# A change to a kernel

A Trainium2 kernel in raw Bass. Each change is traced through the code before it is run; then its result is given, and at the end why.

## The inputs

From the reference program:

~~~python
kernel_name = 'mk_recurrent_d1_jaxref_r4_ee35cf'
_drawn_inputs = setup_inputs
def setup_inputs(seed: int=0):
    np.random.seed(seed)
    _w = jnp.asarray
    def _L0_attn_setup():
        import jax, jax.numpy as jnp
        import numpy as np
        N_HEADS = 16
        ROPE_BASE = 10000.0
        def _rope(x):
            B, L, H, Dh = x.shape
            half = Dh // 2
            inv_freq = 1.0 / ROPE_BASE ** (jnp.arange(0, half, dtype=jnp.float32) / half)
            ang = jnp.arange(L, dtype=jnp.float32)[:, None] * inv_freq[None, :]
            cos = jnp.concatenate([jnp.cos(ang), jnp.cos(ang)], axis=-1).astype(x.dtype)
            sin = jnp.concatenate([jnp.sin(ang), jnp.sin(ang)], axis=-1).astype(x.dtype)
            cos = cos[None, :, None, :]
            sin = sin[None, :, None, :]
            x1, x2 = (x[..., :half], x[..., half:])
            rot = jnp.concatenate([-x2, x1], axis=-1)
            return x * cos + rot * sin
        key = jax.random.key(seed)
        k1, k2, k3 = jax.random.split(key, 3)
        B, L, D = (2, 512, 256)
        x = jax.random.normal(k1, (B, L, D), dtype=jnp.float32)
        w_qkv = jax.random.normal(k2, (3 * D, D), dtype=jnp.float32) * D ** (-0.5)
        w_out = jax.random.normal(k3, (D, D), dtype=jnp.float32) * D ** (-0.5)
        return {'x': x, 'w_qkv': w_qkv, 'w_out': w_out}
    _L0_attn_in = _L0_attn_setup()
    def _L0_ffn_setup():
        import jax, jax.numpy as jnp
        import numpy as np
        B, S, H, E, D = (4, 1024, 256, 8, 64)
        key = jax.random.key(seed)
        k0, k1, k2, k3, k4 = jax.random.split(key, 5)
        scale_h = 1.0 / np.sqrt(H)
        scale_d = 1.0 / np.sqrt(D)
        return {'x': jax.random.normal(k0, (B, S, H), dtype=jnp.float32), 'gate_w': jax.random.normal(k1, (E, H), dtype=jnp.float32) * scale_h, 'wg': jax.random.normal(k2, (E, H, D), dtype=jnp.float32) * scale_h, 'wu': jax.random.normal(k3, (E, H, D), dtype=jnp.float32) * scale_h, 'wd': jax.random.normal(k4, (E, D, H), dtype=jnp.float32) * scale_d}
    _L0_ffn_in = _L0_ffn_setup()
    _d = {'L0_attn_x': _L0_attn_in['x'], 'L0_attn_w_qkv': _L0_attn_in['w_qkv'], 'L0_attn_w_out': _L0_attn_in['w_out'], 'L0_ffn_gate_w': _L0_ffn_in['gate_w'], 'L0_ffn_wg': _L0_ffn_in['wg'], 'L0_ffn_wu': _L0_ffn_in['wu'], 'L0_ffn_wd': _L0_ffn_in['wd']}
    _x0 = _d['L0_attn_x']
    _d['L0_attn_x'] = jax.random.normal(jax.random.fold_in(jax.random.key(seed), 1), (2, 2048, 256), dtype=_x0.dtype)
    del _x0
    return _d
def setup_inputs(seed=0):
    import zlib
    import numpy as np
    out = dict(_drawn_inputs(seed))
    spreads = {}
    factors = {}
    for name, (base, spread) in spreads.items():
        noise = np.random.default_rng([zlib.crc32(name.encode()), seed]).standard_normal(out[name].shape)
        drawn = base * np.exp(spread * noise) if base else spread * noise
        out[name] = jnp.asarray(drawn.astype(out[name].dtype))
    for name, factor in factors.items():
        out[name] = (out[name] * factor).astype(out[name].dtype)
    return out
~~~

## The kernel

This version passes the check below. Parts that the changes do not touch are left out, as marked.

~~~python
import concourse.bass as bass
from concourse import mybir
from contextlib import ExitStack
def layer_kernel(nc, x_in, w_in, wout_in, wg_in, wu_in, wd_in, rope_in, ident_in, rank_in, out):
    F32, BF16, F32R = mybir.dt.float32, mybir.dt.bfloat16, mybir.dt.float32r
    ALU, ACT, AX = mybir.AluOpType, mybir.ActivationFunctionType, mybir.AxisListType
    B, L, D = 2, 2048, 256
    H, DH = 16, 16
    E, DE = 8, 64
    P = 128
    NT = B * L // P
    GT = 4
    NG = NT // GT
    W = GT * P
    KC = D // P
    KB = L // P
    XCUT = (0, GT, 2 * GT, 4 * GT, NT)
    LAG = 2
    EARLY = KB + 4
    NF = NT + E - 1
    ZR = 3
    FG = 3
    XR = 3
    SC = 14
    FB = 2
    QK = 2 * D
    VG = D + E
    NPART = 2
    KR = 3 * DH
    KS = KR + NPART
    ABASE = 64
    HM = 2 * KC
    NM = NPART * HM
    NH = B * H
    QT = L // W
    SCALE = DH ** -0.5
    EPS = 1e-5
    NC = B * KC
    NR = 4
    CP = NH // 2 // NC
    LOADS = 4
    CUTS = 4
    NBB = 3
    PVB = 3
    AB = 4
    AHEAD = KB + 5
    x_v = x_in.rearrange("b (t p) d -> p (b t) d", p=P)
    out_v = out.rearrange("b (t p) d -> p (b t) d", p=P)
    ctx = ExitStack()
    with ctx:
        def sb(name, shape, dt=F32):
            return ctx.enter_context(nc.sbuf_tensor(name, shape, dt))
        def sem(name):
            return ctx.enter_context(nc.semaphore(name))
        parts_d = nc.dram_tensor("parts_d", (NPART, 2, B * D, L), F32, kind="Internal").ap()
        onum_d = nc.dram_tensor("onum_d", (B * D, L), F32, kind="Internal").ap()
        orec_d = nc.dram_tensor("orec_d", (NH, L), F32, kind="Internal").ap()
        xs_d = nc.dram_tensor("xs_d", (NF * P, D), F32, kind="Internal").ap()
        ys_d = nc.dram_tensor("ys_d", (NF * P, D), F32, kind="Internal").ap()
        x_sb = sb("x_sb", [P, NT, D])
        v_sb = sb("v_sb", [P, NT, D])
        gate = sb("gate", [P, NT, D])
        rope = sb("rope", [P, NT, 3 * DH // 2])
        ident = sb("ident", [P, P])
        before_b = sb("before_b", [P, P], BF16)
        ones_b = sb("ones_b", [P, P], BF16)
        rank = sb("rank", [P, E])
        mean = sb("mean", [P, NT])
        rstd = sb("rstd", [P, NT])
        qs = [sb(f"qs{i}", [P, L]) for i in range(2)]
        ks = [sb(f"ks{i}", [P, L]) for i in range(2)]
        ARENA = 18800
        arena = sb("arena", [P, ARENA])
        at = [0]
        def cut(shape, dt=F32):
            n = 1
            for s in shape:
                n *= s
            words = n * (2 if dt == BF16 else 4) // 4
            flat = arena[:, at[0]:at[0] + words]
            at[0] += words
            assert at[0] <= ARENA
            if dt == BF16:
                flat = flat.bitcast(BF16)
            if len(shape) == 1:
                return flat
            names = "abcd"[:len(shape)]
            return flat.rearrange(f"p ({' '.join(names)}) -> p {' '.join(names)}", **dict(zip(names, shape)))
        w_sb = cut([KC, QK + VG])
        xnT = [cut([KC, W]) for _ in range(2)]
        qk_s = [cut([QK]) for _ in range(GT)]
        setup_at = at[0]
        stats = cut([NT, 6])
        tmp = cut([4, NT])
        at[0] = setup_at
        ra = [cut([QK]) for _ in range(2)]
        rb = [cut([QK]) for _ in range(2)]
        rq = [cut([QK]) for _ in range(2)]
        logits = cut([NT, E])
        GROUPS_END = at[0]
        at[0] = 0
        onum = cut([NC, L])
        orec = cut([L])
        HEADS_AT = at[0]
        assert HEADS_AT >= GROUPS_END
        at[0] = 0
# ... lines 107 to 116 left out
        at[0] = HEADS_AT
# ... lines 118 to 126 left out
        after_prob, at[0] = at[0], res_at
        res = [cut([2, D]) for _ in range(NR)]
        assert at[0] <= after_prob
        at[0] = after_prob
# ... lines 131 to 134 left out
        after_zeros, at[0] = at[0], zeros_at
# ... lines 136 to 143 left out
        at[0] = after_zeros
# ... lines 145 to 153 left out
        ps = ctx.enter_context(nc.psum_tensor("ps", [P, 8, 512], F32))
        def bank_b(i):
            return ps[:, i, :].bitcast(BF16)
        x_loaded = [sem(f"x_loaded{i}") for i in range(len(XCUT) - 1)]
        first_loaded = sem("first_loaded")
        weights_loaded = sem("weights_loaded")
        stats_done = sem("stats_done")
        dve_step = sem("dve_step")
        var_ready = sem("var_ready")
        std_ready = sem("std_ready")
        centered = sem("centered")
        xn_ready = sem("xn_ready")
        xt_done = sem("xt_done")
        xt_out = sem("xt_out")
        qkv_done = sem("qkv_done")
        qkv_out = sem("qkv_out")
        rotated = sem("rotated")
# ... lines 171 to 201 left out
        first_ones = sem("first_ones")
# ... lines 203 to 224 left out
        PSTORES = 16 * NPART * 2
        NW = 2
        NP = NH // 2
        BUSES = [[len(range((i - s) % NBB, KB * QT, NBB)) for i in range(NBB)] for s in range(2)]
        PAIR_BUSES = [BUSES[0][i] + BUSES[1][i] for i in range(NBB)]
        NB2 = KB // 2
        ENDT = KB // 2
        SETUP_STEPS = 14
        from_one = [*pv_done, *exp_done, *o_out, *o_stored, *a_reduced, *spread_in, *rec_stored]
        counters_set = sem("counters_set")
        def past(n):
            return n + 1
        def b_bank(s, kb, c):
            return (kb * QT + c + s) % NBB
        def b_before(pi, s, kb, c):
            bank = b_bank(s, kb, c)
            return pi * PAIR_BUSES[bank] + (s * BUSES[0][bank] + (kb * QT + c) // NBB)
        block = ctx.enter_context(nc.Block())
        def stack_loads(eng, head, qstack, kstack, base, done):
            rows = bass.ds(head * DH, DH)
            eng.dma_start(qstack[base:base + 2 * DH, :],
                          parts_d[0, 0, rows, :].unsqueeze(0).to_broadcast([2, DH, L])).then_inc(done, 16)
            eng.dma_start(qstack[base + 2 * DH:base + 3 * DH, :], parts_d[1, 0, rows, :]).then_inc(done, 16)
            eng.dma_start(kstack[base:base + 2 * DH, :], parts_d[:, 1, rows, :]).then_inc(done, 16)
            eng.dma_start(kstack[base + 2 * DH:base + 3 * DH, :], parts_d[0, 1, rows, :]).then_inc(done, 16)
        @block.sync
        def _(sp):
            for i, (lo, hi) in enumerate(zip(XCUT, XCUT[1:])):
                sp.dma_start(x_sb[:, lo:hi, :], x_v[:, lo:hi, :]).then_inc(x_loaded[i], 16)
            sp.wait_ge(counters_set, 1)
            def clear_rows(i):
                sp.wait_ge(pads_zeroed, 1)
                sp.dma_start(xs_d[i * ZR * P:(i + 1) * ZR * P, :].rearrange("(p z) d -> p z d", z=ZR),
                             zeros).then_inc(rows_zeroed, 16)
            for p in range(NT // 2):
                b, t = divmod(p, KB // 2)
                sp.wait_ge(pt_out, 2 * p + 2)
                for m in range(NPART * 2):
                    a, qk = divmod(m, 2)
                    sp.dma_start(parts_d[a, qk, b * D:(b + 1) * D, t * 2 * P:(t + 1) * 2 * P].rearrange(
                        "(c p) t -> p c t", p=P),
                        pst[p % 2][:, m * KC:(m + 1) * KC, :]).then_inc(parts_stored[p % 2], 16)
                if p == NT // 4 - 1:
                    for i in range(2):
                        sp.wait_ge(parts_stored[i], PSTORES * NT // 8)
                    sp.wait_ge(first_ones, 2)
                    stack_loads(sp, 0, qs[0], ks[0], ABASE, a_loaded[0])
                if p == NT // 4:
                    stack_loads(sp, 0, qs[0], ks[0], 0, loaded[0])
                if p == NT // 4 + 1:
                    stack_loads(sp, 1, qs[1], ks[1], ABASE, a_loaded[1])
                if p == NT // 4 + 2:
                    stack_loads(sp, 1, qs[1], ks[1], 0, loaded[1])
                if p < NF // ZR:
                    clear_rows(p)
            def load_a(head, s):
                stack_loads(sp, head, qs[s], ks[s], ABASE, a_loaded[s])
            def load(head, s):
                stack_loads(sp, head, qs[s], ks[s], 0, loaded[s])
            def shift(head, s):
                sp.wait_ge(mrow_ready, head + 1)
                for q in range(4):
                    sp.dma_start(qs[s][KR:KS, :].rearrange("a (t q i) -> a t q i", q=4, i=32)[:, :, q, :],
                                 mrow[32 * q:32 * (q + 1), :]).then_inc(shift_loaded[s], 16)
            def store_sums(head, s, pi):
                sp.wait_ge(o_out[s], past(pi + 1))
                sp.wait_ge(rec_stored[s], past(pi * 16))
                sp.dma_start(spread[s], osb[s][0:P:32, :]).then_inc(spread_in[s], 16)
                for c in range(QT):
                    sp.dma_start(onum_d[bass.ds(head * DH, DH), c * W:(c + 1) * W],
                                 osb[s][32 * c + 1:32 * c + 1 + DH, :]).then_inc(o_stored[s], 16)
            def store_inverse(head, s, pi):
                sp.wait_ge(rec_ready[s], pi + 1 + s)
                sp.dma_start(orec_d[bass.ds(head, 1), :].rearrange("h (c t) -> (h c) t", t=L // P),
                             spread[s]).then_inc(rec_stored[s], 16)
            def load_chunk(m, p0, p1):
                rows = slice(p0 * 2 * DH, p1 * 2 * DH)
                heads = slice((m * CP + p0) * 2, (m * CP + p1) * 2)
                if m:
                    sp.wait_ge(chunk_weighed, m)
                for s in range(2):
                    sp.wait_ge(o_stored[s], past(16 * QT * (m * CP + p1)))
                sp.dma_start(onum[rows, m, :], onum_d[m * P + rows.start:m * P + rows.stop, :]).then_inc(chunk_loaded, 16)
                for s in range(2):
                    sp.wait_ge(rec_stored[s], past(16 * (m * CP + p1)))
                src = orec_d[heads, :].unsqueeze(1).to_broadcast([(p1 - p0) * 2, DH, L])
                sp.dma_start(orec[rows, :], src).then_inc(chunk_loaded, 16)
            shift(0, 0)
            for i in range(2):
# ... lines 314 to 316 left out
            def load_sorted(g):
                if g >= XR:
                    sp.wait_ge(xs_turned, (g - XR + 1) * FG)
                sp.dma_start(xs[g % XR], xs_d[g * FG * P:(g + 1) * FG * P, :].rearrange(
                    "(z p) d -> p z d", p=P)).then_inc(xs_loaded[g % XR], 16)
            def store_sorted(g):
                sp.wait_ge(y_out, (g + 1) * FG)
                sp.dma_start(ys_d[g * FG * P:(g + 1) * FG * P, :].rearrange("(z p) d -> p z d", p=P),
                             ysb[g % XR]).then_inc(y_stored[g % XR], 16)
            def load_experts():
                sp.wait_ge(won_ready, 1)
                for k in range(KC):
                    for i, src in enumerate((wg_in, wu_in)):
                        sp.dma_start(wgu[:, k, :, i * DE:(i + 1) * DE],
                                     src[:, k, :].rearrange("p (e f) -> p e f", f=DE)).then_inc(expert_weights, 16)
                for i in range(2):
                    sp.dma_start(wd2[0:DE, :, :].rearrange("p (c i) d -> p c i d", i=2)[:, :, i, :],
                                 wd_in[i * DE:(i + 1) * DE, :, :]).then_inc(expert_weights, 16)
            def experts():
                sp.wait_ge(rows_sorted, 16 * NT)
                for g in range(XR):
                    load_sorted(g)
                for g in range(NF // FG):
                    if XR <= g + XR - 1 < NF // FG:
                        load_sorted(g + XR - 1)
                    store_sorted(g)
# ... lines 343 to 362 left out
            for m in range(NC):
# ... lines 364 to 366 left out
                if m == 0:
                    for i in range(XR):
                        sp.wait_ge(y_stored[i], 16 * len(range(i, NF // FG, XR)))
                if not peeled:
                    load_chunk(m, 0, CP)
# ... lines 372 to 376 left out
        def _(act):
            for dst, src in ((ident[:], ident_in), (w_sb, w_in)):
                act.dma_start(dst, src).then_inc(first_loaded, 16)
            for dst, src in ((rope[:], rope_in), (rank[:], rank_in)):
                act.dma_start(dst, src).then_inc(weights_loaded, 16)
            act.dma_start(wo_sb, wout_in).then_inc(wo_loaded, 16)
            act.wait_ge(counters_set, 1)
            act.wait_ge(var_ready, 1)
            nc.scalar.activation(tmp[:, 3, 0:GT], tmp[:, 2, 0:GT], ACT.Sqrt).then_inc(std_ready, 1)
            def xt_copy(n, i):
                act.wait_ge(xt_done, n * 2 + (i + 1))
                if n > 1:
                    act.wait_ge(qkv_done, (n - 1) * GT)
                nc.scalar.copy(xnT[n % 2][:, :, i * 2 * P:(i + 1) * 2 * P],
                               ps[:, 4, :].rearrange("p (k t) -> p k t", k=KC)).then_inc(xt_out, 1)
            def qkv_copy(t):
                o = 2 * (t % 2)
                act.wait_ge(qkv_done, t + 1)
                if t >= GT:
                    act.wait_ge(rotated, t - GT + 1)
                nc.scalar.copy(qk_s[t % GT], ps[:, o, :])
                nc.scalar.copy(v_sb[:, t:t + 1, :], ps[:, o + 1, 0:D].unsqueeze(1))
                nc.scalar.copy(logits[:, t, :], ps[:, o + 1, D:VG]).then_inc(qkv_out, 1)
            def high_part(t):
                p, half = divmod(t, 2)
                act.wait_ge(pt_done, t + 1)
                if p >= 2 and half == 0:
                    act.wait_ge(parts_stored[p % 2], p // 2 * PSTORES)
                nc.scalar.copy(pst[p % 2][:, 0:HM, half * P:(half + 1) * P].bitcast(F32R),
                               ps[:, 5, :].rearrange("p (m t) -> p m t", m=HM)).then_inc(hi_out, 1)
            xt_copy(0, 0)
            xt_copy(0, 1)
            act.wait_ge(var_ready, 2)
            nc.scalar.activation(tmp[:, 3, GT:NT], tmp[:, 2, GT:NT], ACT.Sqrt).then_inc(std_ready, 1)
            for t in range(NT):
                n, j = divmod(t, GT)
                qkv_copy(t)
                if j < 2 and n + 1 < NG:
                    xt_copy(n + 1, j)
                if t >= LAG:
                    high_part(t - LAG)
            for t in range(NT - LAG, NT):
                high_part(t)
            act.wait_ge(counts_done, 1)
            nc.scalar.copy(counts, ps[:, 0, 0:2 * E]).then_inc(counts_out, 1)
            for i in range(2):
                act.wait_ge(parts_stored[i], PSTORES * NT // 4)
            def turned_out(i):
                act.wait_ge(xs_turned, i + 1)
                nc.scalar.copy(xsT[i % 2], ps[:, AB, 0:D].rearrange("p (k t) -> p k t", k=KC)).then_inc(xs_out, 1)
            def experts():
                turned_out(0)
                for i in range(NF + 2):
                    if i < NF:
                        act.wait_ge(hid_done, i + 1)
                        if i >= 2:
                            act.wait_ge(inter_ready, i - 1)
                        nc.scalar.activation(hr[i % 2], ps[:, AB + 1, 0:DE], ACT.Relu).then_inc(relu_done, 1)
                    if i + 1 < NF:
                        turned_out(i + 1)
                    if i >= 2:
                        act.wait_ge(y_done, i - 1)
                        g, z = divmod(i - 2, FG)
                        if g >= XR and z == 0:
                            act.wait_ge(y_stored[g % XR], g // XR * 16)
                        nc.scalar.activation(ysb[g % XR][:, z, :], ps[:, AB + 3, 0:D], ACT.Silu).then_inc(y_out, 1)
                act.wait_ge(xs_out, NF)
                nc.scalar.activation(xsT[0][:, 0, 0:1], xsT[0][:, 0, 0:1], ACT.Exp)
            def sums_out(s, pi):
                act.wait_ge(pv_done[1], past(pi * KB + (s + 1) * NB2))
                act.wait_ge(spread_in[s], past(pi * 16))
                act.wait_ge(o_stored[s], past(pi * (16 * QT)))
                nc.scalar.copy(osb[s], ps[:, PVB, :]).then_inc(o_out[s], 1)
            def exps(pi, s, first):
                for kb in range(KB):
                    act.wait_ge(pv_done[kb % 2], past(pi * KB + (s * NB2 + kb // 2)))
                    for c in range(QT):
                        bank = b_bank(s, kb, c)
                        act.wait_ge(scored[bank], b_before(pi, s, kb, c) + 1)
                        nc.scalar.activation(prob[kb % 2][:, c * W:(c + 1) * W], ps[:, bank, :], ACT.Exp,
                                             scale=SCALE).then_inc(exp_done[bank], 1)
                        if kb == 0 and c == 2 and not first:
                            sums_out(1 - s, pi - 1 + s)
# ... lines 460 to 469 left out
            for b in range(B):
                for i in range(ENDT):
                    n = b * ENDT + i
                    act.wait_ge(res_ready[n % NR], n // NR + 1)
                    act.dma_start(out_v[:, 2 * n:2 * n + 2, :], res[n % NR]).then_inc(res_stored[n % NR], 16)
            for i in range(NR):
                act.wait_ge(res_stored[i], 16 * B * ENDT // NR)
        @block.vector
        def _(dve):
            base, count = [0], [0]
            def link(ins, wait=True):
                count[0] += 1
                ins.then_inc(dve_step, 1)
                if wait:
                    dve.wait_ge(dve_step, base[0] + count[0])
            def moments(k, pieces):
                ts = slice(XCUT[pieces[0]], XCUT[pieces[-1] + 1])
                for i in pieces:
                    dve.wait_ge(x_loaded[i], 16)
                    for t in range(XCUT[i], XCUT[i + 1]):
                        nc.vector.bn_stats(stats[:, t, :], x_sb[:, t, :]).then_inc(stats_done, 1)
                dve.wait_ge(stats_done, ts.stop)
                link(nc.vector.tensor_tensor(mean[:, ts], stats[:, ts, 1], stats[:, ts, 4], ALU.add))
                link(nc.vector.tensor_scalar(mean[:, ts], mean[:, ts], 0.5, None, ALU.mult))
                link(nc.vector.tensor_tensor(tmp[:, 0, ts], stats[:, ts, 1], stats[:, ts, 4], ALU.subtract))
                link(nc.vector.tensor_tensor(tmp[:, 0, ts], tmp[:, 0, ts], tmp[:, 0, ts], ALU.mult))
                link(nc.vector.tensor_tensor(tmp[:, 1, ts], stats[:, ts, 2], stats[:, ts, 5], ALU.add))
                link(nc.vector.tensor_scalar(tmp[:, 1, ts], tmp[:, 1, ts], 1.0 / D, EPS, ALU.mult, ALU.add))
                nc.vector.scalar_tensor_tensor(out=tmp[:, 2, ts], in0=tmp[:, 0, ts], scalar=0.25, in1=tmp[:, 1, ts],
                                               op0=ALU.mult, op1=ALU.add).then_inc(var_ready, 1)
                dve.wait_ge(std_ready, k + 1)
                link(nc.vector.reciprocal(rstd[:, ts], tmp[:, 3, ts]))
            dve.wait_ge(counters_set, 1)
            for i in range(2):
                nc.vector.memset(ks[i][32:64, :], -1.0).then_inc(first_ones, 1)
            dve.wait_ge(first_loaded, 16 * 2)
            moments(0, (0,))
            for j in range(GT):
                ins = nc.vector.tensor_scalar(gate[:, j, :], x_sb[:, j, :], mean[:, j:j + 1], rstd[:, j:j + 1],
                                              ALU.subtract, ALU.mult)
            ins.then_inc(xn_ready, 1)
            moments(1, (1, 2, 3))
            dve.wait_ge(weights_loaded, 16 * NW)
            def rotate(t):
                tab = rope[:, t:t + 1, :]
                hd = DH // 2
                dve.wait_ge(qkv_out, t + 1)
                q2 = qk_s[t % GT].rearrange("p (h d) -> p h d", d=hd)
                q4 = qk_s[t % GT].rearrange("p (h a d) -> p h a d", a=2, d=hd)
                u4 = ra[t % 2].rearrange("p (h d) -> p h d", d=hd)
                b4 = rb[t % 2].rearrange("p (h a d) -> p h a d", a=2, d=hd)
                if t >= 2:
                    dve.wait_ge(rope_done, t - 1)
                nc.vector.tensor_tensor(u4, q2, tab[:, :, 0:hd].to_broadcast([P, 2 * QK // DH, hd]), ALU.mult)
                nc.vector.tensor_tensor(b4[:, :, 0, :], q4[:, :, 1, :],
                                        tab[:, :, 2 * hd:3 * hd].to_broadcast([P, QK // DH, hd]), ALU.mult)
                nc.vector.tensor_tensor(b4[:, :, 1, :], q4[:, :, 0, :],
                                        tab[:, :, hd:2 * hd].to_broadcast([P, QK // DH, hd]), ALU.mult).then_inc(rotated, 1)
            def low_part(t):
                dve.wait_ge(hi_out, t + 1)
                p, half = divmod(t, 2)
                here = slice(half * P, (half + 1) * P)
                nc.vector.tensor_tensor(pst[p % 2][:, HM:NM, here].bitcast(F32R),
                                        ps[:, 5, :].rearrange("p (m t) -> p m t", m=HM),
                                        pst[p % 2][:, 0:HM, here], ALU.subtract).then_inc(pt_out, 1)
            def reduce_early(t, u):
                dve.wait_ge(a_scored[u], t + 1)
                nc.vector.tensor_reduce(most[0][:, t, u:u + 1], ps[:, 6:8, :], AX.XY, ALU.max).then_inc(a_reduced[u], 1)
            assert count[0] == SETUP_STEPS
            for t in range(NT):
                if t >= EARLY:
                    reduce_early(t - EARLY, 0)
                rotate(t)
                if t >= EARLY:
                    reduce_early(t - EARLY, 1)
                if t >= LAG:
                    low_part(t - LAG)
            for t in range(NT - LAG, NT):
                low_part(t)
            nc.vector.memset(spread[1], 1.0)
            def reduce(t, head_slot, tile, u):
                dve.wait_ge(a_scored[u], t + 1)
                nc.vector.tensor_reduce(most[head_slot][:, tile, u:u + 1], ps[:, AB + 2 * u:AB + 2 + 2 * u, :], AX.XY,
                                        ALU.max).then_inc(a_reduced[u], 1)
            def cut_maxima(k, head, head_slot, slot_before=None, uses=None):
                if k == 0:
                    for u in range(2):
                        dve.wait_ge(a_reduced[u], past(head * KB + KB))
                    link(nc.vector.tensor_reduce(best_m, most[head_slot], AX.X, ALU.max), wait=False)
                else:
                    dve.wait_ge(dve_step, base[0] + count[0])
                if k == 1:
                    link(nc.vector.tensor_copy(mpart[:, 0:KB].bitcast(F32R), best_m), wait=False)
# ... lines 563 to 569 left out
            routed = [0]
            def route(ins):
                routed[0] += 1
                ins.then_inc(route_step, 1)
                dve.wait_ge(route_step, routed[0])
            def choose():
                full = [P, NT, E]
                dve.wait_ge(rows_zeroed, 16 * (NF // ZR))
                route(nc.vector.tensor_reduce(best_l, logits, AX.X, ALU.max))
                route(nc.vector.tensor_tensor(hit, logits, best_l.unsqueeze(2).to_broadcast(full), ALU.is_equal))
                route(nc.vector.tensor_tensor(hit, hit, rank[:].unsqueeze(1).to_broadcast(full), ALU.mult))
                route(nc.vector.tensor_reduce(best_l, hit, AX.X, ALU.max))
                nc.vector.tensor_tensor(won, hit, best_l.unsqueeze(2).to_broadcast(full), ALU.is_equal).then_inc(won_ready, 1)
                nc.vector.memset(ends[0][:, 0:E], 0.0)
                route(nc.vector.memset(ends[1][:, 0:E], 0.0))
# ... lines 585 to 599 left out
                route(nc.vector.tensor_tensor(past_end, tile_no.unsqueeze(2).to_broadcast([P, NF, E]),
                                              end.unsqueeze(1).to_broadcast([P, NF, E]), ALU.is_ge))
                route(nc.vector.tensor_reduce(expert_f, past_end, AX.X, ALU.add))
                route(nc.vector.tensor_scalar(expert_f, expert_f, float(E - 1), None, ALU.min))
                nc.vector.tensor_copy(expert, expert_f).then_inc(expert_ready, 1)
            choose()
            for t in range(NT - EARLY, KB):
                for u in range(2):
                    reduce(t, 0, t, u)
            base[0], count[0] = SETUP_STEPS, 0
            for k in range(CUTS):
                cut_maxima(k, 0, 0)
            for t in range(KB, AHEAD):
# ... lines 613 to 615 left out
            def invert(s, n):
                dve.wait_ge(spread_in[s], past(n * 16))
                nc.vector.reciprocal(spread[s], spread[s]).then_inc(rec_ready[s], 1)
# ... lines 619 to 630 left out
            def pair(pi, last_pair):
                for s in range(2):
                    for kb in range(KB):
                        step(pi, last_pair, s, kb)
            def experts():
                for i in range(NF + 1):
                    if i < NF:
                        dve.wait_ge(relu_done, i + 1)
                        nc.vector.tensor_tensor(hu[i % 2], hr[i % 2], ps[:, AB + 1, DE:2 * DE], ALU.mult).then_inc(hu_ready, 1)
                        dve.wait_ge(hu_ready, i + 1)
                        if i == 0:
# ... lines 642 to 644 left out
                        nc.vector.tensor_tensor(inter[i % 2][:, 0:DE], hu[i % 2], hr[i % 2],
                                                ALU.mult).then_inc(inter_ready, 1)
                    if i >= 1:
                        dve.wait_ge(inter_turned, i)
# ... lines 649 to 665 left out
            for b in range(B):
                for i in range(ENDT):
                    n = b * ENDT + i
                    if n == ENDT - 2:
                        dve.wait_ge(chunk_loaded, 16 * 2 * (NC + 1))
                        for t in range(QT):
                            sl = onum[:, NC - 1, t * W:(t + 1) * W]
                            nc.vector.tensor_tensor(sl, sl, orec[:, t * W:(t + 1) * W], ALU.mult).then_inc(normed, 1)
                    if n == 0:
                        dve.wait_ge(gate_ready, 16 * NT)
# ... lines 676 to 683 left out
        def _(pool):
            for counter in from_one:
                pool.sem_inc(counter, 1)
            pool.sem_inc(counters_set, 1)
            def step(ins):
                done[0] += 1
                ins.then_inc(pool_step, 1)
                pool.wait_ge(pool_step, done[0])
            done = [0]
            TT = nc.gpsimd.tensor_tensor
# ... lines 694 to 697 left out
            nc.gpsimd.iota(tile_no, [[1, NF]], base=0, channel_multiplier=0, allow_small_or_imprecise_dtypes=True)
            for i in range(2):
                nc.gpsimd.memset(held[i][:, 0:KB, :], 0.0)
            for s in range(2):
                ins = nc.gpsimd.memset(vst[s], 1.0)
            ins.then_inc(consts_ready, 1)
            pool.wait_ge(dve_step, SETUP_STEPS)
            def normal(n):
                tiles = slice(n * GT, (n + 1) * GT)
                TT(gate[:, tiles, :], x_sb[:, tiles, :], mean[:, tiles].unsqueeze(2).to_broadcast([P, GT, D]),
                   ALU.subtract).then_inc(centered, 1)
                pool.wait_ge(centered, n)
                TT(gate[:, tiles, :], gate[:, tiles, :], rstd[:, tiles].unsqueeze(2).to_broadcast([P, GT, D]),
                   ALU.mult).then_inc(xn_ready, 1)
            def add_turned(t):
                pool.wait_ge(rotated, t + 1)
                if t >= 2:
                    pool.wait_ge(pt_done, t - 1)
                TT(rq[t % 2], ra[t % 2], rb[t % 2], ALU.add).then_inc(rope_done, 1)
            normal(1)
            normal(2)
            for t in range(NT):
                add_turned(t)
                n, j = divmod(t, GT)
                if j == 2 and n + 3 < NG:
                    normal(n + 3)
            def route():
                pool.wait_ge(won_ready, 1)
                d, i = 1, 0
                while d < NT:
                    if d == 1:
                        step(nc.gpsimd.tensor_copy(held[1][:, KB:, :], won))
                        i = 1
                    a, b = held[i], held[1 - i]
                    step(TT(b[:, KB:, :], a[:, KB:, :], a[:, KB - d:KB - d + NT, :], ALU.add))
                    i, d = 1 - i, 2 * d
                so_far = held[i]
                nc.gpsimd.tensor_copy(own_b, so_far[:, KB + NT - 1, :]).then_inc(own_ready, 1)
                return so_far
            def place(so_far):
                pool.wait_ge(off_ready, 1)
                full = [P, NT, E]
                step(TT(hit, so_far[:, KB:, :], off.unsqueeze(1).to_broadcast(full), ALU.add))
                step(TT(hit, hit, won, ALU.mult))
                for n in (4, 2):
                    step(TT(hit[:, :, 0:n], hit[:, :, 0:n], hit[:, :, n:2 * n], ALU.add))
                step(TT(pos_f.unsqueeze(2), hit[:, :, 0:1], hit[:, :, 1:2], ALU.add))
                step(nc.gpsimd.tensor_copy(pos, pos_f))
                pool.wait_ge(rows_zeroed, 16 * (NF // ZR))
                pool.wait_ge(xn_ready, NG)
            def scatter(lo, hi):
                for t in range(lo, hi):
                    if t:
                        pool.wait_ge(rows_sorted, 16 * t)
                    nc.gpsimd.indirect_dma_start(xs_d, bass.IndirectOffsetOnAxis(ap=pos[:, t:t + 1], axis=0),
                                                 gate[:, t, :], None).then_inc(rows_sorted, 16)
            def collect(lo, hi):
                if lo == 0:
                    for i in range(XR):
                        pool.wait_ge(y_stored[i], 16 * len(range(i, NF // FG, XR)))
                    pool.wait_ge(rows_sorted, 16 * NT)
                for t in range(lo, hi):
                    if t:
                        pool.wait_ge(gate_ready, 16 * t)
                    nc.gpsimd.indirect_dma_start(gate[:, t, :], None, ys_d,
                                                 bass.IndirectOffsetOnAxis(ap=pos[:, t:t + 1], axis=0)).then_inc(gate_ready, 16)
            def stage(b, j, s, pi):
                pool.wait_ge(o_out[s], past(pi))
                h = j * 2 + s
                pool.wait_ge(consts_ready, 1)
                nc.gpsimd.tensor_copy(vst[s][:, :, 1:1 + DH],
                                      v_sb[:, b * KB:(b + 1) * KB, bass.ds(h * DH, DH)]).then_inc(v_staged[s], 1)
            def weigh(m):
                pool.wait_ge(chunk_loaded, 16 * 2 * (m + 1))
                nc.gpsimd.tensor_tensor(onum[:, m, :], onum[:, m, :], orec, ALU.mult).then_inc(chunk_weighed, 1)
# ... lines 773 to 804 left out
        def _(pe):
            pe.wait_ge(counters_set, 1)
            pe.wait_ge(first_loaded, 16 * 2)
            def turn_x(n, i):
                pe.wait_ge(xn_ready, n + 1)
                if n or i:
                    pe.wait_ge(xt_out, n * 2 + i)
                for j in range(2 * i, 2 * i + 2):
                    for k in range(KC):
                        last = nc.tensor.transpose(ps[:, 4, (2 * k + j % 2) * P:(2 * k + j % 2 + 1) * P],
                                                   gate[:, n * GT + j, k * P:(k + 1) * P], ident[:])
                last.then_inc(xt_done, 1)
            def qkv(t):
# ... lines 818 to 828 left out
                last.then_inc(qkv_done, 1)
            def turn_q(t):
                pe.wait_ge(rope_done, t + 1)
                if t:
                    pe.wait_ge(pt_out, t)
                for q in range(HM):
                    last = nc.tensor.transpose(ps[:, 5, q * P:(q + 1) * P], rq[t % 2][:, q * P:(q + 1) * P], ident[:])
                last.then_inc(pt_done, 1)
            def score_early(t, u):
                if u:
                    pe.wait_ge(a_reduced[0], past(t + 1))
                elif t:
                    pe.wait_ge(a_reduced[1], past(t))
                else:
                    pe.wait_ge(a_loaded[0], 16 * LOADS)
                for h in range(2):
                    last = nc.tensor.matmul(ps[:, 6 + h, :], qs[0][ABASE:ABASE + KR, t * P:(t + 1) * P].bitcast(F32R),
                                            ks[0][ABASE:ABASE + KR, (2 * u + h) * W:(2 * u + h + 1) * W].bitcast(F32R),
                                            start=True, stop=True)
                last.then_inc(a_scored[u], 1)
# ... lines 849 to 855 left out
                if j < 2 and n + 1 < NG:
                    turn_x(n + 1, j)
                if t >= LAG:
                    turn_q(t - LAG)
                if t >= EARLY:
                    score_early(t - EARLY, 1)
            for t in range(NT - LAG, NT):
                turn_q(t)
            def score_a(t, head_slot, tile, c):
                u, half = divmod(c, 2)
                if half == 0:
                    pe.wait_ge(a_reduced[u], past(t))
                ins = nc.tensor.matmul(ps[:, AB + c, :], qs[head_slot][ABASE:ABASE + KR, tile * P:(tile + 1) * P].bitcast(F32R),
                                       ks[head_slot][ABASE:ABASE + KR, c * W:(c + 1) * W].bitcast(F32R), start=True, stop=True)
                if half:
                    ins.then_inc(a_scored[u], 1)
            def score(pi, s, kb, c):
                bank = b_bank(s, kb, c)
                pe.wait_ge(exp_done[bank], past(b_before(pi, s, kb, c)))
                nc.tensor.matmul(ps[:, bank, :], ks[s][0:KS, kb * P:(kb + 1) * P].bitcast(F32R),
                                 qs[s][0:KS, c * W:(c + 1) * W].bitcast(F32R), start=True, stop=True).then_inc(scored[bank], 1)
            def weigh_values(pi, s, kb):
                if kb == 0:
                    pe.wait_ge(v_staged[s], pi + 1)
                    pe.wait_ge(o_out[1 - s], past(pi + s))
                for c in range(1, QT):
                    pe.wait_ge(exp_done[b_bank(s, kb, c)], past(b_before(pi, s, kb, c) + 1))
                for c in range(QT):
                    last = nc.tensor.matmul(ps[32 * c:32 * (c + 1), PVB, :], vst[s][:, kb, :],
                                            prob[kb % 2][:, c * W:(c + 1) * W],
                                            start=(kb == 0), stop=(kb == KB - 1))
                last.then_inc(pv_done[kb % 2], 1)
            pe.wait_ge(pt_out, NT)
            pe.wait_ge(qkv_out, NT)
            for t in range(NT - EARLY, AHEAD):
                if t == KB:
                    pe.wait_ge(a_loaded[1], 16 * LOADS)
                for c in range(QT):
                    score_a(t, t // KB, t % KB, c)
            pe.wait_ge(own_ready, 1)
            nc.tensor.matmul(ps[:, 0, 0:E], before_b[:], own_b, start=True, stop=True)
            nc.tensor.matmul(ps[:, 0, E:2 * E], ones_b[:], own_b, start=True, stop=True).then_inc(counts_done, 1)
            pe.wait_ge(counts_out, 1)
            pe.wait_ge(loaded[0], 16 * LOADS)
            pe.wait_ge(shift_loaded[0], 64)
            for c in range(QT - 1):
                score(0, 0, 0, c)
            def pair(pi, last_pair):
                for s in range(2):
                    for kb in range(KB):
# ... lines 906 to 911 left out
                        if with_a and ahead % KB == 0:
                            pe.wait_ge(a_loaded[a_slot], (pi + 2) * (16 * LOADS))
                        for c in range(QT):
                            if c == 0:
                                score(pi, s, kb, QT - 1)
                            elif with_b:
                                if c == 1 and kb == KB - 1:
                                    pe.wait_ge(loaded[b_slot], (pi + 1 + s) * (16 * LOADS))
                                    pe.wait_ge(shift_loaded[b_slot], (pi + 1 + s) * 64)
                                score(b_pi, b_slot, (kb + 1) % KB, c - 1)
# ... lines 922 to 924 left out
            def turn_sorted(i):
                g, z = divmod(i, FG)
                if z == 0:
                    pe.wait_ge(xs_loaded[g % XR], (g // XR + 1) * 16)
                if i:
                    pe.wait_ge(xs_out, i)
                for k in range(KC):
                    last = nc.tensor.transpose(ps[:, AB, k * P:(k + 1) * P], xs[g % XR][:, z, k * P:(k + 1) * P], ident[:])
                last.then_inc(xs_turned, 1)
# ... lines 934 to 994 left out
def kernel(L0_attn_x, L0_attn_w_qkv, L0_attn_w_out, L0_ffn_gate_w, L0_ffn_wg, L0_ffn_wu, L0_ffn_wd):
# ... lines 996 to 999 left out
    def rows(a):
        return np.ascontiguousarray(a.reshape(-1, 128, a.shape[-1]).transpose(1, 0, 2))
# ... lines 1002 to 1007 left out
    arrays = {
# ... lines 1009 to 1014 left out
        "rope": np.tile(rows(table), (1, x.shape[0], 1)),
        "ident": np.eye(128, dtype=np.float32),
        "rank": np.tile(np.arange(e, 0, -1, dtype=np.float32), (128, 1)),
# ... lines 1018 to 1020 left out
    for name, a in arrays.items():
        feed[f"in_{name}"] = a
        args.append(nc.dram_tensor(f"in_{name}", a.shape, mybir.dt.from_np(a.dtype), kind="ExternalInput").ap())
    args.append(nc.dram_tensor("out", x.shape, mybir.dt.float32, kind="ExternalOutput").ap())
# ... lines 1025 to 1028 left out
~~~

## The check

Each version is built for the chip and then run in the instruction-level simulator with its race detector on. The run must end, and the outputs must be finite and agree with the reference within bounds. A version can fail by a data race, a semaphore race, a deadlock, NaN or inf, wrong values, a read of memory that it has not written, or a refusal by the build. The simulator fills memory that was never written with NaN and refuses most reads of bytes that still belong to an earlier tile.

## Change 1, to the kernel above

~~~diff
--- before.py
+++ after.py
@@ -38,7 +38,7 @@
     NC = B * KC
     NR = 4
     CP = NH // 2 // NC
-    LOADS = 4
+    LOADS = 6
     CUTS = 4
     NBB = 3
     PVB = 3
@@ -67,6 +67,8 @@
         rank = sb("rank", [P, E])
         mean = sb("mean", [P, NT])
         rstd = sb("rstd", [P, NT])
+        shift_x = sb("shift_x", [P, NT])
+        table_in = sb("table_in", [P, 2])
         qs = [sb(f"qs{i}", [P, L]) for i in range(2)]
         ks = [sb(f"ks{i}", [P, L]) for i in range(2)]
         ARENA = 18800
@@ -89,10 +91,8 @@
         w_sb = cut([KC, QK + VG])
         xnT = [cut([KC, W]) for _ in range(2)]
         qk_s = [cut([QK]) for _ in range(GT)]
-        setup_at = at[0]
         stats = cut([NT, 6])
         tmp = cut([4, NT])
-        at[0] = setup_at
         ra = [cut([QK]) for _ in range(2)]
         rb = [cut([QK]) for _ in range(2)]
         rq = [cut([QK]) for _ in range(2)]
@@ -161,7 +161,7 @@
         dve_step = sem("dve_step")
         var_ready = sem("var_ready")
         std_ready = sem("std_ready")
-        centered = sem("centered")
+        norm_ready = sem("norm_ready")
         xn_ready = sem("xn_ready")
         xt_done = sem("xt_done")
         xt_out = sem("xt_out")
@@ -229,7 +229,7 @@
         PAIR_BUSES = [BUSES[0][i] + BUSES[1][i] for i in range(NBB)]
         NB2 = KB // 2
         ENDT = KB // 2
-        SETUP_STEPS = 14
+        SETUP_STEPS = 7 * (len(XCUT) - 1)
         from_one = [*pv_done, *exp_done, *o_out, *o_stored, *a_reduced, *spread_in, *rec_stored]
         counters_set = sem("counters_set")
         def past(n):
@@ -242,11 +242,10 @@
         block = ctx.enter_context(nc.Block())
         def stack_loads(eng, head, qstack, kstack, base, done):
             rows = bass.ds(head * DH, DH)
-            eng.dma_start(qstack[base:base + 2 * DH, :],
-                          parts_d[0, 0, rows, :].unsqueeze(0).to_broadcast([2, DH, L])).then_inc(done, 16)
-            eng.dma_start(qstack[base + 2 * DH:base + 3 * DH, :], parts_d[1, 0, rows, :]).then_inc(done, 16)
-            eng.dma_start(kstack[base:base + 2 * DH, :], parts_d[:, 1, rows, :]).then_inc(done, 16)
-            eng.dma_start(kstack[base + 2 * DH:base + 3 * DH, :], parts_d[0, 1, rows, :]).then_inc(done, 16)
+            for i, (q_part, k_part) in enumerate(((0, 0), (0, 1), (1, 0))):
+                at = base + i * DH
+                eng.dma_start(qstack[at:at + DH, :], parts_d[q_part, 0, rows, :]).then_inc(done, 16)
+                eng.dma_start(kstack[at:at + DH, :], parts_d[k_part, 1, rows, :]).then_inc(done, 16)
         @block.sync
         def _(sp):
             for i, (lo, hi) in enumerate(zip(XCUT, XCUT[1:])):
@@ -264,6 +263,8 @@
                     sp.dma_start(parts_d[a, qk, b * D:(b + 1) * D, t * 2 * P:(t + 1) * 2 * P].rearrange(
                         "(c p) t -> p c t", p=P),
                         pst[p % 2][:, m * KC:(m + 1) * KC, :]).then_inc(parts_stored[p % 2], 16)
+                for i in range(2 * p, min(2 * p + 2, NF // ZR)):
+                    clear_rows(i)
                 if p == NT // 4 - 1:
                     for i in range(2):
                         sp.wait_ge(parts_stored[i], PSTORES * NT // 8)
@@ -275,8 +276,6 @@
                     stack_loads(sp, 1, qs[1], ks[1], ABASE, a_loaded[1])
                 if p == NT // 4 + 2:
                     stack_loads(sp, 1, qs[1], ks[1], 0, loaded[1])
-                if p < NF // ZR:
-                    clear_rows(p)
             def load_a(head, s):
                 stack_loads(sp, head, qs[s], ks[s], ABASE, a_loaded[s])
             def load(head, s):
@@ -380,9 +379,21 @@
             for dst, src in ((rope[:], rope_in), (rank[:], rank_in)):
                 act.dma_start(dst, src).then_inc(weights_loaded, 16)
             act.dma_start(wo_sb, wout_in).then_inc(wo_loaded, 16)
+            def root(k):
+                ts = slice(XCUT[k], XCUT[k + 1])
+                act.wait_ge(var_ready, k + 1)
+                nc.scalar.activation(tmp[:, 3, ts], tmp[:, 2, ts], ACT.Sqrt).then_inc(std_ready, 1)
+            def normal(t):
+                if t % GT == 0:
+                    act.wait_ge(norm_ready, max(k for k in range(len(XCUT) - 1) if XCUT[k] <= t) + 1)
+                ins = nc.scalar.activation(gate[:, t, :], x_sb[:, t, :], ACT.Identity, bias=shift_x[:, t:t + 1],
+                                           scale=rstd[:, t:t + 1])
+                if t % GT == GT - 1:
+                    ins.then_inc(xn_ready, 1)
             act.wait_ge(counters_set, 1)
-            act.wait_ge(var_ready, 1)
-            nc.scalar.activation(tmp[:, 3, 0:GT], tmp[:, 2, 0:GT], ACT.Sqrt).then_inc(std_ready, 1)
+            act.wait_ge(first_ones, 1)
+            nc.scalar.activation(table_in[32:64, 0:1], ks[0][32:64, 0:1], ACT.Sqrt, scale=0.0)
+            root(0)
             def xt_copy(n, i):
                 act.wait_ge(xt_done, n * 2 + (i + 1))
                 if n > 1:
@@ -406,8 +417,10 @@
                                ps[:, 5, :].rearrange("p (m t) -> p m t", m=HM)).then_inc(hi_out, 1)
             xt_copy(0, 0)
             xt_copy(0, 1)
-            act.wait_ge(var_ready, 2)
-            nc.scalar.activation(tmp[:, 3, GT:NT], tmp[:, 2, GT:NT], ACT.Sqrt).then_inc(std_ready, 1)
+            root(1)
+            for t in range(GT, 2 * GT):
+                normal(t)
+            root(2)
             for t in range(NT):
                 n, j = divmod(t, GT)
                 qkv_copy(t)
@@ -415,8 +428,13 @@
                     xt_copy(n + 1, j)
                 if t >= LAG:
                     high_part(t - LAG)
+                if t + 2 * GT < NT:
+                    normal(t + 2 * GT)
+                if t == 2 * GT - 1:
+                    root(3)
             for t in range(NT - LAG, NT):
                 high_part(t)
+            nc.scalar.activation(table_in[32:64, 1:2], ks[0][32:64, 0:1], ACT.Exp, scale=0.0)
             act.wait_ge(counts_done, 1)
             nc.scalar.copy(counts, ps[:, 0, 0:2 * E]).then_inc(counts_out, 1)
             for i in range(2):
@@ -482,12 +500,11 @@
                 ins.then_inc(dve_step, 1)
                 if wait:
                     dve.wait_ge(dve_step, base[0] + count[0])
-            def moments(k, pieces):
-                ts = slice(XCUT[pieces[0]], XCUT[pieces[-1] + 1])
-                for i in pieces:
-                    dve.wait_ge(x_loaded[i], 16)
-                    for t in range(XCUT[i], XCUT[i + 1]):
-                        nc.vector.bn_stats(stats[:, t, :], x_sb[:, t, :]).then_inc(stats_done, 1)
+            def statistics(lo, hi):
+                for t in range(lo, hi):
+                    nc.vector.bn_stats(stats[:, t, :], x_sb[:, t, :]).then_inc(stats_done, 1)
+            def moments(k):
+                ts = slice(XCUT[k], XCUT[k + 1])
                 dve.wait_ge(stats_done, ts.stop)
                 link(nc.vector.tensor_tensor(mean[:, ts], stats[:, ts, 1], stats[:, ts, 4], ALU.add))
                 link(nc.vector.tensor_scalar(mean[:, ts], mean[:, ts], 0.5, None, ALU.mult))
@@ -497,18 +514,30 @@
                 link(nc.vector.tensor_scalar(tmp[:, 1, ts], tmp[:, 1, ts], 1.0 / D, EPS, ALU.mult, ALU.add))
                 nc.vector.scalar_tensor_tensor(out=tmp[:, 2, ts], in0=tmp[:, 0, ts], scalar=0.25, in1=tmp[:, 1, ts],
                                                op0=ALU.mult, op1=ALU.add).then_inc(var_ready, 1)
+            def inverse(k):
+                ts = slice(XCUT[k], XCUT[k + 1])
                 dve.wait_ge(std_ready, k + 1)
                 link(nc.vector.reciprocal(rstd[:, ts], tmp[:, 3, ts]))
+                nc.vector.scalar_tensor_tensor(out=shift_x[:, ts], in0=mean[:, ts], scalar=-1.0, in1=rstd[:, ts],
+                                               op0=ALU.mult, op1=ALU.mult).then_inc(norm_ready, 1)
             dve.wait_ge(counters_set, 1)
             for i in range(2):
                 nc.vector.memset(ks[i][32:64, :], -1.0).then_inc(first_ones, 1)
-            dve.wait_ge(first_loaded, 16 * 2)
-            moments(0, (0,))
-            for j in range(GT):
-                ins = nc.vector.tensor_scalar(gate[:, j, :], x_sb[:, j, :], mean[:, j:j + 1], rstd[:, j:j + 1],
-                                              ALU.subtract, ALU.mult)
-            ins.then_inc(xn_ready, 1)
-            moments(1, (1, 2, 3))
+            for k in range(2):
+                dve.wait_ge(x_loaded[k], 16)
+                statistics(XCUT[k], XCUT[k + 1])
+                moments(k)
+                inverse(k)
+                if k == 0:
+                    for j in range(GT):
+                        ins = nc.vector.tensor_scalar(gate[:, j, :], x_sb[:, j, :], mean[:, j:j + 1], rstd[:, j:j + 1],
+                                                      ALU.subtract, ALU.mult)
+                    ins.then_inc(xn_ready, 1)
+            dve.wait_ge(x_loaded[2], 16)
+            statistics(XCUT[2], XCUT[3])
+            moments(2)
+            inverse(2)
+            dve.wait_ge(x_loaded[3], 16)
             dve.wait_ge(weights_loaded, 16 * NW)
             def rotate(t):
                 tab = rope[:, t:t + 1, :]
@@ -535,7 +564,6 @@
             def reduce_early(t, u):
                 dve.wait_ge(a_scored[u], t + 1)
                 nc.vector.tensor_reduce(most[0][:, t, u:u + 1], ps[:, 6:8, :], AX.XY, ALU.max).then_inc(a_reduced[u], 1)
-            assert count[0] == SETUP_STEPS
             for t in range(NT):
                 if t >= EARLY:
                     reduce_early(t - EARLY, 0)
@@ -544,8 +572,16 @@
                     reduce_early(t - EARLY, 1)
                 if t >= LAG:
                     low_part(t - LAG)
-            for t in range(NT - LAG, NT):
-                low_part(t)
+                if t < 2 * GT:
+                    statistics(XCUT[3] + 2 * t, XCUT[3] + 2 * t + 2)
+                if t == 2 * GT - 1:
+                    moments(3)
+                    inverse(3)
+                    assert count[0] == SETUP_STEPS
+            for t in range(NT, NT + LAG):
+                reduce_early(t - EARLY, 0)
+                low_part(t - LAG)
+                reduce_early(t - EARLY, 1)
             nc.vector.memset(spread[1], 1.0)
             def reduce(t, head_slot, tile, u):
                 dve.wait_ge(a_scored[u], t + 1)
@@ -603,7 +639,7 @@
                 route(nc.vector.tensor_scalar(expert_f, expert_f, float(E - 1), None, ALU.min))
                 nc.vector.tensor_copy(expert, expert_f).then_inc(expert_ready, 1)
             choose()
-            for t in range(NT - EARLY, KB):
+            for t in range(NT + LAG - EARLY, KB):
                 for u in range(2):
                     reduce(t, 0, t, u)
             base[0], count[0] = SETUP_STEPS, 0
@@ -701,26 +737,13 @@
             for s in range(2):
                 ins = nc.gpsimd.memset(vst[s], 1.0)
             ins.then_inc(consts_ready, 1)
-            pool.wait_ge(dve_step, SETUP_STEPS)
-            def normal(n):
-                tiles = slice(n * GT, (n + 1) * GT)
-                TT(gate[:, tiles, :], x_sb[:, tiles, :], mean[:, tiles].unsqueeze(2).to_broadcast([P, GT, D]),
-                   ALU.subtract).then_inc(centered, 1)
-                pool.wait_ge(centered, n)
-                TT(gate[:, tiles, :], gate[:, tiles, :], rstd[:, tiles].unsqueeze(2).to_broadcast([P, GT, D]),
-                   ALU.mult).then_inc(xn_ready, 1)
             def add_turned(t):
                 pool.wait_ge(rotated, t + 1)
                 if t >= 2:
                     pool.wait_ge(pt_done, t - 1)
                 TT(rq[t % 2], ra[t % 2], rb[t % 2], ALU.add).then_inc(rope_done, 1)
-            normal(1)
-            normal(2)
             for t in range(NT):
                 add_turned(t)
-                n, j = divmod(t, GT)
-                if j == 2 and n + 3 < NG:
-                    normal(n + 3)
             def route():
                 pool.wait_ge(won_ready, 1)
                 d, i = 1, 0
@@ -859,8 +882,10 @@
                     turn_q(t - LAG)
                 if t >= EARLY:
                     score_early(t - EARLY, 1)
-            for t in range(NT - LAG, NT):
-                turn_q(t)
+            for t in range(NT, NT + LAG):
+                score_early(t - EARLY, 0)
+                turn_q(t - LAG)
+                score_early(t - EARLY, 1)
             def score_a(t, head_slot, tile, c):
                 u, half = divmod(c, 2)
                 if half == 0:
@@ -887,7 +912,7 @@
                 last.then_inc(pv_done[kb % 2], 1)
             pe.wait_ge(pt_out, NT)
             pe.wait_ge(qkv_out, NT)
-            for t in range(NT - EARLY, AHEAD):
+            for t in range(NT + LAG - EARLY, AHEAD):
                 if t == KB:
                     pe.wait_ge(a_loaded[1], 16 * LOADS)
                 for c in range(QT):
~~~

### Trace

1. Hunks in order:
- `LOADS` goes 4 to 6. `shift_x` [P, 32] and `table_in` [P, 2] are new.
- `stats` and `tmp` keep their own arena words.
- `centered` is replaced by `norm_ready`. `SETUP_STEPS` becomes 28.
- `stack_loads` issues six 16-row DMAs.
- `clear_rows` moves and runs two per trip.
- ScalarE gains `root`, `normal`, a dummy Sqrt and a dummy Exp, both reading `ks[0][32:64, 0:1]`.
- VectorE splits its moments into four pieces, with the last inside the `t` loop.
- Tail loops on VectorE and TensorE score tiles 12 and 13 early; later ranges start at `NT + LAG - EARLY`.
- GpSimd loses `normal` and its wait on `dve_step`.

2. Space.
- Arena words: 1552 + 2048 + 2048 + 192 + 128 + 3072 + 256 = 9296. `HEADS_AT` = 4·2048 + 2048 = 10240, so the printed assert holds.
- Visible SBUF bytes per partition: x, v and gate 98304; rope 3072; ident 512; two bf16 tables 512; rank, mean and rstd 288; qs and ks 32768; arena 75200. That is 210656, and the new tensors add 136, giving 210792. The Trainium skill's SBUF page puts about 208 KiB (212992) as usable.
- The layouts at lines 107 to 116 are left out, so overlays of the moved `logits` cannot be checked further.

3. `stack_loads`. The old stacks were q0, q0, q1 and k0, k1, k0. The pairs (0,0), (0,1), (1,0) give the same rows at offsets 0, 16 and 32. The name `at` is local to this function, so the list used by `cut` is untouched. Printed waits are `16 * LOADS` or multiples of it: 96 per stack, matching six increments of 16.

4. `clear_rows`. NF // ZR = 39 // 3 = 13. Trips p = 0..5 clear 0..11, p = 6 clears 12, and p = 7 has an empty range. The count stays 13, as `rows_zeroed, 16 * (NF // ZR)` expects.

5. VectorE setup. `moments` has six links and `inverse` one, so 4·7 = 28 matches the assert.
- Pieces are tiles 0–3, 4–7, 8–15 and 16–31. In the loop `statistics(16 + 2t, 18 + 2t)` for t = 0..7 covers 16..31, after `dve.wait_ge(x_loaded[3], 16)`. `moments(3)` then waits `stats_done` at 32.
- `shift_x` reads `rstd` after the link wait, and `mean` was linked earlier. It is -mean·rstd, so Identity gives x·rstd - mean·rstd, the same normalisation.
- `rotate` starts while `stats` and `tmp` are live, but `ra` no longer shares their words.

6. Could ScalarE and VectorE wait in a ring?
- `root(1)` needs `var_ready` 2. Between its two pieces VectorE waits only for `std_ready` 1 and the input, and `std_ready` 1 comes from `root(0)`.
- At t = 7 ScalarE has issued `qkv_copy(7)` and `high_part(5)` before `root(3)`. VectorE needs exactly `rotate(7)` and `low_part(5)` before `moments(3)`. `inverse(3)` takes `std_ready` 4 from `root(3)`, and `normal(16)` at t = 8 then sees `norm_ready` 4. No ring.
- TensorE at t = 4 wants `xn_ready` 3 for `turn_x(2, 0)`. ScalarE's trip t = 3 issues `normal(11)`, which increments it, and that trip needs nothing from TensorE's t = 4. Generally group n+1 is normalised by the end of trip 4n-1.

7. `xn_ready` now has two incrementing engines. VectorE raises it to 1 before the `norm_ready` 2 increment on its own queue. ScalarE's first increment comes after it waits for `norm_ready` 2. Each threshold therefore has one fixed source. GpSimd's `place` waits `xn_ready` at NG = 8, seven from ScalarE and one from VectorE. GpSimd's removed wait protected `mean` and `rstd` reads that no longer exist there; `add_turned` keeps `rotated`.

8. Tail loops. EARLY = 20, so t = 32 and 33 give score tiles 12 and 13; the later loops begin at 14.
- `score_early(12, 0)` waits `a_reduced[1]` at 13, which with the initial 1 means twelve reductions, the last at VectorE t = 31.
- `turn_q(30)` waits `pt_out` 30, met by `low_part(29)`. `score_early(12, 1)` waits `a_reduced[0]` 14, met by `reduce_early(12, 0)`. VectorE keeps the same order, so no ring.
- `score_a(14, …)` waits `a_reduced[u]` at 15, which means 14 reductions. Banks 4 and 5 are released by `qkv_out` and `pt_out` waits.

9. The dummy Sqrt. `act.wait_ge(first_ones, 1)` follows the memset of `ks[0][32:64, :]`, the first of two on one engine. With scale 0.0 the result is finite. The later DMA overwrite comes after `pt_out` 18, which needs `hi_out` from ScalarE after this read. That read is ordered before the overwrite. `table_in` is never read.

10. The dummy Exp: `nc.scalar.activation(table_in[32:64, 1:2], ks[0][32:64, 0:1], ACT.Exp, scale=0.0)`, issued after `high_part(31)`. Who has written `ks[0][32:64, 0:1]` by then? At p = NT // 4 = 8 SP runs `stack_loads(sp, 0, qs[0], ks[0], 0, loaded[0])`. Its i = 2 trip has `at` = 32 and writes `kstack[32:48, :]`, column 0 included. So rows 32..47 of the read are the target of that DMA.

11. Is the DMA's completion seen by ScalarE before the Exp? Only `loaded[0]` reports it. Its first printed wait is TensorE's `pe.wait_ge(loaded[0], 16 * LOADS)`, after `counts_out`; that is later than the Exp, which precedes `act.wait_ge(counts_done, 1)`. `score_early` waits `a_loaded[0]`, which covers rows 64 to 111 only.

12. Could another wait cover it indirectly? `high_part(30)` waits `parts_stored[1]` at 7·64 = 448, so stores through p = 13, issued after the load, have landed. The Trainium skill's DMA page states that completion is not FIFO per issuing engine and that a later DMA's semaphore says nothing about an earlier one's data. SP itself waits on no `loaded[0]` in that loop. The DMA write and the ScalarE read of `ks[0][32:48, 0:1]` therefore have no ordering. In time the load is probably finished, and scale 0.0 hides its values, but neither is a dependency.

13. Weighing. Counts, space, semaphore sources and queue rings close on the printed lines. The one fault is the unordered read in the dummy Exp, absent from the kernel before. The forecast is a data race reported there. The remaining doubt is whether the detector takes the later stores on the SP queue as ordering the load, which would let the version pass.

Verdict before the run: it fails with a data race (chance of passing: 29 in 100).

### Result

The version passed the check. It also gave the right result on a Trainium2 chip.

## Why change 1 passed

A near version read memory that it had not written, or went out of bounds:

~~~text
RuntimeError: Attempt to read data for sbuf tensor ks0 (id: 19) accessed memory that's partially uninitialized
~~~

From that version to this one:

~~~diff
--- before.py
+++ after.py
@@ -69,4 +69,5 @@
         rstd = sb("rstd", [P, NT])
         shift_x = sb("shift_x", [P, NT])
+        table_in = sb("table_in", [P, 2])
         qs = [sb(f"qs{i}", [P, L]) for i in range(2)]
         ks = [sb(f"ks{i}", [P, L]) for i in range(2)]
@@ -392,5 +393,5 @@
             act.wait_ge(counters_set, 1)
             act.wait_ge(first_ones, 1)
-            nc.scalar.activation(tmp[:, 3, 0:1], ks[0][:, 0:1], ACT.Sqrt, scale=0.0)
+            nc.scalar.activation(table_in[32:64, 0:1], ks[0][32:64, 0:1], ACT.Sqrt, scale=0.0)
             root(0)
             def xt_copy(n, i):
@@ -426,13 +427,13 @@
                 if j < 2 and n + 1 < NG:
                     xt_copy(n + 1, j)
+                if t >= LAG:
+                    high_part(t - LAG)
+                if t + 2 * GT < NT:
+                    normal(t + 2 * GT)
                 if t == 2 * GT - 1:
                     root(3)
-                if t + 2 * GT < NT:
-                    normal(t + 2 * GT)
-                if t >= LAG:
-                    high_part(t - LAG)
             for t in range(NT - LAG, NT):
                 high_part(t)
-            nc.scalar.activation(tmp[:, 3, 0:1], tmp[:, 3, 0:1], ACT.Exp, scale=0.0)
+            nc.scalar.activation(table_in[32:64, 1:2], ks[0][32:64, 0:1], ACT.Exp, scale=0.0)
             act.wait_ge(counts_done, 1)
             nc.scalar.copy(counts, ps[:, 0, 0:2 * E]).then_inc(counts_out, 1)
~~~

The easiest place to break is the table warm-up on ScalarE, which reads `ks[0]` when only part of it exists. Rows 32 to 63 are written by `nc.vector.memset(ks[i][32:64, :], -1.0)`, and `act.wait_ge(first_ones, 1)` follows the first memset, that of `ks[0]`. The read `ks[0][32:64, 0:1]` stays inside those rows. The near version read `ks[0][:, 0:1]`, all 128 partitions; its message, partially uninitialized `ks0`, names that tensor. The rule, from the message and the check, is that every byte such a warm-up reads must have been written; `scale=0.0` does not excuse it here.

The same edit also restores an order. At t = 7 the near version placed `root(3)` before `high_part(5)`. VectorE's `low_part(5)` waits for `hi_out` 6 before `moments(3)`, while `root(3)` waits for `var_ready` 4 from `moments(3)`: a ring by the printed code, not run, since the message came earlier.

The Exp's read after the stack load is likely covered too. `high_part(30)` needs `parts_stored[1]` at 448, so every store of p = 9, 11 and 13, issued after the load, has fully counted. By the Trainium skill's DMA page each engine's increment lands only after its earlier writes, and both shapes allow 16 engines.

The trace in hindsight. Step 12 went wrong, and step 13 built on it. It found the covering wait, `high_part(30)` at 448, then dismissed it because "completion is not FIFO per issuing engine". That sentence concerns a later DMA on fewer engines than the earlier one. The engine counts were never worked out. The load moves 16 rows, and the stores have 128 partitions on their slowest dimension, so by the DMA page's divisor rule both use k = 16. The page also says the increment is a strongly ordered write behind every earlier write of that engine. The count cannot be met early: the p = 15 stores wait for `pt_out` 32, which needs `high_part(30)` and `high_part(31)` first. Which ordering rule the detector applies is not printed, but the pass agrees with this. Steps 6 and 9 closed the ring and the first warm-up read correctly.

To carry over. When a dummy activation is added only to load a table, check that its operand covers only rows already written. Before calling a DMA unordered with it, work out k for that DMA and for later DMAs on the same queue whose full count the reading engine has awaited.
